# A change to a kernel

A Trainium2 kernel in raw Bass. Each change is traced through the code before it is run; then its result is given, and at the end why.

## The inputs

The reference program's inputs, by name, type and shape:

~~~text
L0_attn_a_x: float32 [8, 512, 256]
L0_attn_a_Wq: float32 [256, 256]
L0_attn_a_bq: float32 [256]
L0_attn_a_Wk: float32 [256, 256]
L0_attn_a_bk: float32 [256]
L0_attn_a_Wv: float32 [256, 256]
L0_attn_a_bv: float32 [256]
L0_attn_a_Wo: float32 [256, 256]
L0_attn_a_bo: float32 [256]
L0_attn_b_scale1: float32 [256]
L0_attn_b_scale2: float32 [256]
L0_attn_b_wq: float32 [256, 256]
L0_attn_b_wk: float32 [256, 256]
L0_attn_b_wv: float32 [256, 256]
L0_attn_b_wg1: float32 [16, 256]
L0_attn_b_bg1: float32 [16]
L0_attn_b_wg2: float32 [256, 16]
L0_attn_b_bg2: float32 [256]
L0_attn_b_wog: float32 [256, 256]
L0_attn_b_bog: float32 [256]
L0_attn_b_wo: float32 [256, 256]
L0_attn_b_w_gate: float32 [1024, 256]
L0_attn_b_w_up: float32 [1024, 256]
L0_attn_b_w_down: float32 [256, 1024]
L0_ffn_router_w: float32 [16, 256]
L0_ffn_router_b: float32 [16]
L0_ffn_w1: float32 [1024, 256]
L0_ffn_b1: float32 [1024]
L0_ffn_w2: float32 [256, 1024]
L0_ffn_b2: float32 [256]
~~~

## The kernel

This version passes the check below. Parts that the changes do not touch are left out, as marked.

~~~python
from contextlib import ExitStack
import concourse.bass as bass
from concourse import mybir
ALU = mybir.AluOpType
ACT = mybir.ActivationFunctionType
AX_X = mybir.AxisListType.X
F32 = mybir.dt.float32
F32R = mybir.dt.float32r
BF16 = mybir.dt.bfloat16
P = 128
B, L, D = 8, 512, 256
H, DH = 16, 16
NC = D // P
NT = L // P
HU = P // DH
NPAIR = HU // 2
NMS = NPAIR * NT
# ... lines 18 to 39 left out
assert sum(map(len, SCORES_AT)) == NMS
def tasks_of(b_last, g):
    if not b_last:
        return TASKS[g]
    return [t for t in TASKS[g] if t in (("V", "O0", "mx", "O1") if g == 0 else ("O0", "O1"))]
def per_batch(kinds):
    return sum(t in kinds for g in (0, 1) for t in TASKS[g])
def constant_wait(eng, const):
    eng.wait_ge(const["ready"], const["count"])
class Link:
    def __init__(self, eng, sem, const):
        self.eng, self.sem, self.const, self.base, self.n = eng, sem, const, 0, 0
    def __call__(self, ins, alone=False):
        ins.then_inc(self.sem, 1)
        self.n += 1
        self.eng.wait_ge(self.sem, self.base + self.n)
        if alone:
            tiny = self.const["tiny"]
            self.eng.tensor_copy(tiny[:, 1:2], tiny[:, 0:1])
    def enter(self, i, per):
        self.start, self.per = self.n + self.base, per
        self.base, self.n = self.start + per * i, 0
    def leave(self, times):
        assert self.n == self.per, (self.n, self.per)
        self.base, self.n = self.start + self.per * times, 0
def attention(nc, ctx, dram, sb, ps, sem, const):
    xT = sb("xT", [P, NC, L], F32)
    q_st = [sb(f"q_st{i}", [P, NPAIR, L], F32R) for i in range(2)]
    k_st = [sb(f"k_st{i}", [P, NPAIR, L], F32R) for i in range(2)]
    qk_hi = [sb(n, [P, L], F32R) for n in ("q_hi", "k_hi")]
    qk_lo = [sb(n, [P, L], F32R) for n in ("q_lo", "k_lo")]
    def parts_of(w):
        return (first[0:2], first[2:4]) if isinstance(w, int) and w == 1 else (qk_hi, qk_lo)
    vz = [sb(f"vz{i}", [P, NT, HU, OR], F32) for i in range(2)]
    pT = [sb(f"pT{i}", [P, 2, L], F32) for i in range(PT_BUFS)]
    oT = [sb(f"oT{i}", [P, L], F32) for i in range(2)]
    mean_sb = [sb(f"mean{i}", [HU, L], F32) for i in range(2)]
    m_hi = sb("m_hi", [HU, L], F32R)
    m_lo = sb("m_lo", [HU, L], F32R)
    sp_u = sb("sp_u", [HU, L], F32)
    w_q = [sb(f"wq_a{i}", [P, NC, D], F32R) for i in range(2)]
    w_k = [sb(f"wk_a{i}", [P, NC, D], F32R) for i in range(2)]
    w_v = sb("wv_a", [P, NC, D], F32)
    sb("below_weights", [P, WEIGHTS_END], F32)
    x_in = sb("x_in", [P, NT, D], F32)
    with ExitStack() as own:
        own.enter_context(nc.sbuf_tensor("oa_first", [P, 2 * NT, D], F32))
        first = [own.enter_context(nc.sbuf_tensor(f"first{n}", [P, L], F32R)) for n in range(4)]
    oa = sb("oa", [P, B * NT, D], F32)
    xn = sb("xn", [P, NT, D], F32)
    xT_hi = sb("xT_hi", [P, NC, L], F32R)
    xT_lo = sb("xT_lo", [P, NC, L], F32R)
    xT_parts = (xT_hi, xT_lo)
    mx = sb("mx", [P, NT, HU], F32)
    ksum = sb("ksum", [P, 2], F32)
    kmean = sb("kmean", [P, HU], F32)
    kmean_w = [sb(f"kmean_w{i}", [P, P], F32R) for i in range(2)]
    spars = sb("spars", [P, L], F32)
    race = sb("race", [P, PADS + L], F32)
    top8 = sb("top8", [P, 8], F32)
    sel = sb("sel", [P, L], F32)
    selT = sb("selT", [P, NT, P], F32)
    rden = sb("rden", [P, NT, HG], F32)
    stat = sb("stat", [P, NT, 6], F32)
    mv = sb("mv", [P, NT, 2], F32)
    ve = sb("ve", [P, NT], F32)
    rstd = sb("rstd", [P, NT], F32)
    stage = [oa[:, NC * n:NC * (n + 1), :] for n in range(3)]
    w_o = [sb(f"wo_a{i}", [P, NC, D], F32R) for i in range(2)]
    bq = sb("bq", [P, NC], F32)
    bk = sb("bk", [P, NC], F32)
    bkL = sb("bkL", [P, NC], F32)
    bv_all = sb("bv_all", [P, D], F32)
    bo_all = sb("bo_all", [P, D], F32)
    head_of = sb("head_of", [P, HU], F32)
    ident, minus_half = const["ident"], const["minus_half"]
    bank = [ps[:, k, :] for k in range(8)]
    o_bank, misc = bank[6], bank[7]
    w_in, w_ready = sem("w_in"), sem("w_ready")
    stage_in = [sem(f"stage_in{n}") for n in range(3)]
    x_loaded, x_next, xn_ready = sem("x_loaded"), sem("x_next"), sem("xn_ready")
    var_ready, rstd_ready = sem("var_ready"), sem("rstd_ready")
    xT_ready, xT_split = sem("xT_ready"), sem("xT_split")
# ... lines 123 to 129 stand in the diff
    sT_done, exp_done, pT_free = sem("sT_done"), sem("exp_done"), sem("pT_free")
    oT_ready = sem("oT_ready")
    task_done, task_free = sem("task_done"), sem("task_free")
    m_ready, m_in, sp_in = sem("m_ready"), sem("m_in"), sem("sp_in")
    sp_out = sem("sp_out")
    sel_ready, selT_done, selT_ready = sem("sel_ready"), sem("selT_done"), sem("selT_ready")
    pool_init, dve_init = sem("pool_init"), sem("dve_init")
    dve_link = sem("dve_link")
    NPRO = len(TASKS_FIRST)
    NTASK = sum(map(len, TASKS))
    def task_no(b, last, g, kind):
        names = [(g_, t) for g_ in (0, 1) for t in tasks_of(last, g_)]
        return NPRO + NTASK * b + names.index((g, kind))
    def stack_one(ld, w, which, j, buf, done):
        hi, lo = (parts[which] for parts in parts_of(w))
        for r, src in enumerate(((hi, hi, lo), (hi, lo, hi))[which]):
            for e in range(2):
                ld((q_st, k_st)[which][buf][64 * e + DH * r:64 * e + DH * r + DH, j, :].bitcast(F32),
                   src[(2 * j + e) * DH:(2 * j + e + 1) * DH, :].bitcast(F32), done)
    def sp(eng):
        ld = lambda out, in_, s: eng.dma_start(out, in_).then_inc(s, 16)
        ld(x_in[:, :, :], dram["x"][0].rearrange("(t p) c -> p t c", p=P), x_loaded)
        for n, name in enumerate(("Wq", "Wk", "Wo")):
            ld(stage[n], dram[name].rearrange("(c p) n -> p c n", p=P), stage_in[n])
        ld(w_v[:, :, :], dram["Wv"].rearrange("(c p) n -> p c n", p=P), w_in)
        ld(bv_all[:, :], dram["bv"].partition_broadcast(P), w_in)
        ld(bo_all[:, :], dram["bo"].partition_broadcast(P), w_in)
        def stack(w, pairs, buf):
# ... lines 158 to 165 stand in the diff
                for r, src in enumerate((m_hi, m_lo)):
                    at = 64 * e + 3 * DH + r
                    ld(q_st[buf][at:at + 1, :, :].bitcast(F32), src[e::2, :].bitcast(F32), m_in)
            ld(dram["spars"][bass.ds(w * HU, HU), :], sp_u[:, :], sp_out)
        eng.wait_ge(dve_init, 2)
        for w in range(2):
            if w:
                eng.wait_ge(pool_init, 7)
            eng.wait_ge(lo_ready, 2 * w + 2)
            stack(w, range(NPAIR // 2 if w else NPAIR), w)
        m_rows(0, 0)
        stack(1, range(NPAIR // 2, NPAIR), 1)
        def step(b, g, last):
            u = 2 * b + g
            if not last:
                eng.wait_ge(lo_ready, 2 * (u + 2) + 2)
                eng.wait_ge(sT_done, NMS * u + NMS // 2)
                stack(u + 2, range(NPAIR // 2), g)
            if not (last and g == 1):
                m_rows(u + 1, 1 - g)
            if not last:
                eng.wait_ge(sT_done, NMS * u + NMS)
                stack(u + 2, range(NPAIR // 2, NPAIR), g)
        with eng.Fori(0, B - 1) as b:
            step(b, 0, False)
            step(b, 1, False)
        step(B - 1, 0, True)
        eng.wait_ge(sp_out, 16 * 2 * B)
        ld(spars[:, :], dram["spars"][:, :], sp_in)
        step(B - 1, 1, True)
    def pool(eng):
        g = nc.gpsimd
        g.memset(head_of[:, :], 1.0).then_inc(pool_init, 1)
        eng.wait_ge(pool_init, 1)
        g.affine_select(out=head_of[:, :], in_=head_of[:, :], compare_op=ALU.is_ge, fill=0.0,
                        base=0, pattern=[[-DH, HU]], channel_multiplier=1).then_inc(pool_init, 1)
        eng.wait_ge(pool_init, 2)
        g.affine_select(out=head_of[:, :], in_=head_of[:, :], compare_op=ALU.is_ge, fill=0.0,
                        base=DH - 1, pattern=[[DH, HU]], channel_multiplier=-1).then_inc(pool_init, 1)
        def power(i):
            eng.wait_ge(var_ready, i + 1)
            g.tensor_tensor(rstd[:, :], ve[:, :], minus_half[:, 0:NT], ALU.pow).then_inc(rstd_ready, 1)
        power(0)
        for buf in range(2):
            g.memset(vz[buf][:, :, :, DH:OR], 1.0).then_inc(pool_init, 1)
# ... lines 211 to 223 stand in the diff
        def layer_norm(i):
            if isinstance(i, int):
                eng.wait_ge(x_loaded, 16)
            else:
                eng.wait_ge(x_next, 16 * i)
            for t in range(NT):
                last = v.bn_stats(stat[:, t, :], x_in[:, t, :])
            link(last, alone=True)
            for t in range(NT):
                last = v.bn_aggr(mv[:, t, :], stat[:, t, :])
            link(last)
            v.tensor_scalar(ve[:, :], mv[:, :, 1], LN_EPS, None, ALU.add).then_inc(var_ready, 1)
        def normalise(i):
            eng.wait_ge(rstd_ready, i + 1)
            for t in range(NT):
                last = v.tensor_scalar(xn[:, t, :], x_in[:, t, :], mv[:, t, 0:1], rstd[:, t:t + 1],
                                       ALU.subtract, ALU.mult)
            last.then_inc(xn_ready, 1)
        def split_x(no, i):
            c = no
            eng.wait_ge(xT_ready, i + 1)
            link(v.tensor_copy(xT_hi[:, c, :], xT[:, c, :]))
            v.tensor_tensor(xT_lo[:, c, :], xT[:, c, :], xT_hi[:, c, :].bitcast(F32),
                            ALU.subtract).then_inc(xT_split, 1)
        def low(which, w, g):
            bias = (bq, bk)[which]
            eng.wait_ge(hi_ready, 2 * w + which + 1)
            hi, lo = parts_of(w)
            v.scalar_tensor_tensor(lo[which][:, :], misc[:, :], bias[:, g:g + 1],
                                   hi[which][:, :].bitcast(F32), ALU.add,
                                   ALU.subtract).then_inc(lo_ready, 1)
            if which == 0:
                return
            link(v.tensor_reduce(ksum[:, 0:1], misc[:, :], AX_X, ALU.add))
            link(v.tensor_tensor(ksum[:, 1:2], ksum[:, 0:1], bkL[:, g:g + 1], ALU.add))
            link(v.tensor_scalar(kmean[:, :], head_of[:, :], ksum[:, 1:2], 1.0 / L, ALU.mult, ALU.mult))
            link(v.tensor_copy(kmean_w[0][:, 0:HU], kmean[:, :]))
            v.tensor_tensor(kmean_w[1][:, 0:HU], kmean[:, :], kmean_w[0][:, 0:HU].bitcast(F32),
                            ALU.subtract).then_inc(kmean_ready, 1)
        def values(g, no):
            eng.wait_ge(task_done, no + 1)
            for gr in range(HU // HG):
                out = vz[g][:, :, gr * HG:(gr + 1) * HG, 0:DH]
                cols = slice(gr * HG * DH, (gr + 1) * HG * DH)
                src = misc[:, :].rearrange("p (t c) -> p t c", t=NT)[:, :, cols].rearrange(
                    "p t (h d) -> p t h d", d=DH)
                bias = bv_all[:, g * P:(g + 1) * P][:, cols].rearrange("p (h d) -> p h d", d=DH)
                last = v.tensor_tensor(out, src, bias.unsqueeze(1).to_broadcast([P, NT, HG, DH]), ALU.add)
            return last
        def score_max(n, i):
            j, qt = divmod(i, NT)
            eng.wait_ge(s_done, n + 1)
            at = 2 * (n % 3) if isinstance(n, int) and n < NMS else 0
            v.tensor_reduce(mx[:, qt, 2 * j:2 * j + 2], ps[:, at:at + 2, :], AX_X, ALU.max).then_inc(max_done, 1)
        def maxima(w, no, par):
            eng.wait_ge(task_done, no + 1)
            if not (isinstance(w, int) and w == 0):
                eng.wait_ge(m_in, 64 * w)
                eng.wait_ge(sp_out, 16 * w)
            link(v.tensor_scalar(m_hi[:, :], misc[0:HU, :], -1.0, None, ALU.mult))
            v.scalar_tensor_tensor(m_lo[:, :], misc[0:HU, :], -1.0, m_hi[:, :].bitcast(F32),
                                   ALU.mult, ALU.subtract)
            eng.wait_ge(mean_ready, w + 1)
            v.tensor_tensor(sp_u[:, :], misc[0:HU, :], mean_sb[par][:, :],
                            ALU.subtract).then_inc(m_ready, 1)
        def outputs(b, g, gr, no):
            eng.wait_ge(task_done, no + 1)
            src = misc[:, :].rearrange("p (t h c) -> p t h c", t=NT, h=HG)
            link(v.reciprocal(rden[:, :, :], src[:, :, :, DH]))
            at = g * P + gr * HG * DH
            out = oa[:, bass.ts(b, NT), at:at + HG * DH].rearrange("p t (h d) -> p t h d", h=HG)
            v.tensor_tensor(out, src[:, :, :, 0:DH],
                            rden[:, :, :].unsqueeze(3).to_broadcast([P, NT, HG, DH]),
                            ALU.mult).then_inc(task_free, 1)
        def split_weight(n, w, scale):
            eng.wait_ge(stage_in[n], 16)
            link(v.tensor_scalar(w[0][:, :, :], stage[n], scale, None, ALU.mult))
            return v.scalar_tensor_tensor(w[1][:, :, :], stage[n], scale, w[0][:, :, :].bitcast(F32),
                                          ALU.mult, ALU.subtract)
        layer_norm(0)
# ... lines 304 to 311 left out
        split_weight(1, w_k, 1.0).then_inc(w_ready, 1)
        v.memset(q_st[0][:, :, :].bitcast(F32), 0.0).then_inc(dve_init, 1)
        for t in kmean_w:
            v.memset(t[:, :].bitcast(F32), 0.0)
        eng.wait_ge(pool_init, 3)
        low(0, 0, 0)
        low(1, 0, 0)
        v.memset(o_bank[:, :], 0.0)
        v.memset(rden[:, :, :], 1.0).then_inc(pT_free, PT_BUFS)
        v.memset(mean_sb[1][:, :], 0.0).then_inc(exp_done, 1)
        v.memset(sp_u[:, :], 0.0).then_inc(task_free, 1)
        v.memset(race[:, 0:PADS], BIG)
        eng.wait_ge(pool_init, 5)
        values(0, TASKS_FIRST.index("V")).then_inc(v_ready, 1)
        low(0, 1, 1)
        low(1, 1, 1)
        for i in range(NMS):
            score_max(i, i)
        split_weight(2, w_o, 1.0)
        maxima(0, TASKS_FIRST.index("mx"), 0)
        def step(b, g, last):
            u = 2 * b + g
            n = 0
            todo = tasks_of(last, g)
            for m in range(NMS):
                scores = 0 if last and g == 1 else len(SCORES_AT[m])
                if last and g == 1 and m in (0, AT["O0"] + 1):
                    choose(range(ROUNDS)[:ROUNDS // 2] if m == 0 else range(ROUNDS)[ROUNDS // 2:])
                if scores:
                    score_max(NMS * (u + 1) + n, n)
                if not last and g == 0 and m == 0:
                    layer_norm(b + 1)
                if not last and g == 0 and m == 1:
                    normalise(b + 1)
                for t in todo:
                    if AT[t] != m:
                        continue
                    no = task_no(b, last, g, t)
                    if t == "V":
                        values(1 - g, no).then_inc(v_ready, 1)
                    elif t[0] == "X":
                        split_x(int(t[1]), 2 * (b + 1) + int(t[1]))
                    elif t in "QK":
                        low("QK".index(t), u + 2, g)
                    elif t[0] == "O":
                        outputs(b, g, int(t[1]), no)
                    elif t == "mx":
                        maxima(u + 1, no, 1 - g)
                if scores == 2:
                    score_max(NMS * (u + 1) + n + 1, n + 1)
                n += scores
        def choose(rounds):
            if rounds[0] == 0:
                eng.wait_ge(sp_in, 16)
                link(v.tensor_scalar(race[:, PADS:], spars[:, ::-1], -1.0, None, ALU.mult))
            for _ in rounds:
                link(v.max(top8[:, :], race[:, :]))
                link(v.match_replace(race[:, :], top8[:, :], race[:, :], GONE))
            if rounds[-1] == ROUNDS - 1:
                v.tensor_scalar(sel[:, :], race[:, PADS:][:, ::-1], GONE, None,
                                ALU.not_equal).then_inc(sel_ready, 1)
        with eng.Fori(0, B - 1) as b:
            link.enter(b, DVE_LINKS)
            step(b, 0, False)
            step(b, 1, False)
            link.leave(B - 1)
        step(B - 1, 0, True)
        step(B - 1, 1, True)
        eng.wait_ge(selT_done, 1)
        v.tensor_copy(selT[:, :, :], bank[0][:, :].rearrange("p (t r) -> p t r", t=NT)).then_inc(selT_ready, 1)
        return link
    def act(eng):
        a = nc.scalar
        a.dma_start(bq[:, :], dram["bq"]).then_inc(w_in, 16)
        a.dma_start(bk[:, :], dram["bk"]).then_inc(w_in, 16)
        def x_out(c, no):
            eng.wait_ge(task_done, no + 1)
            a.activation(xT[:, c, :], misc[:, :], ACT.Copy).then_inc(xT_ready, 1)
        def high(which, w, g, no):
            bias = (bq, bk)[which]
# ... lines 392 to 398 stand in the diff
            eng.wait_ge(task_done, no + 1)
            a.activation(mean_sb[par][:, :], misc[0:HU, :], ACT.Copy).then_inc(mean_ready, 1)
        def o_out(u, gr):
            eng.wait_ge(pT_free, PT_BUFS + NMS * u + NMS // 2 * (gr + 1))
            a.activation(oT[gr][:, :], o_bank[:, :], ACT.Copy).then_inc(oT_ready, 1)
        def exps(u, m):
            n = NMS * u + m
            eng.wait_ge(sT_done, n + 1)
            eng.wait_ge(pT_free, n + 1)
            a.activation(pT[m % PT_BUFS][:, :, :], ps[:, 2 + 2 * (m % 2):4 + 2 * (m % 2), :],
                         ACT.Exp).then_inc(exp_done, 1)
        x_out(0, 0)
        x_out(1, 1)
        eng.wait_ge(w_ready, 1)
        for w in range(2):
            high(0, w, w, TASKS_FIRST.index(f"Q{w}"))
            high(1, w, w, TASKS_FIRST.index(f"K{w}"))
            mean_out(w, TASKS_FIRST.index(f"mean{w}"))
        def step(b, g, last):
            u = 2 * b + g
            todo = tasks_of(last, g)
            for m in range(NMS):
                exps(u, m)
                if m == 0:
                    o_out(u - 1, 1)
                for t in todo:
                    if AT[t] != m:
                        continue
                    no = task_no(b, last, g, t)
                    if t[0] == "X":
                        x_out(int(t[1]), no)
                    elif t in "QK":
                        high("QK".index(t), u + 2, g, no)
                    elif t == "mean":
                        mean_out(g, no)
                    elif t == "O0":
                        o_out(u, 0)
        with eng.Fori(0, B - 1) as b:
            step(b, 0, False)
            step(b, 1, False)
        step(B - 1, 0, True)
        step(B - 1, 1, True)
        o_out(2 * B - 1, 1)
    def pe(eng):
        t_ = nc.tensor
        def x_task(c):
            for t in range(NT):
                last = t_.transpose(misc[:, t * P:(t + 1) * P], xn[:, t, c * P:(c + 1) * P], ident[:, :])
            last.then_inc(task_done, 1)
        def qk_task(which, g):
            w = (w_q, w_k)[which]
            n = 0
            for c in range(NC):
                for i, k in PASSES:
                    last = t_.matmul(misc[:, :], w[i][:, c, g * P:(g + 1) * P], xT_parts[k][:, c, :],
                                     start=n == 0, stop=n == NC * len(PASSES) - 1)
                    n += 1
            last.then_inc(task_done, 1)
        def v_task(g):
            for t in range(NT):
                for c in range(NC):
                    last = t_.matmul(misc[:, t * P:(t + 1) * P], xT[:, c, t * P:(t + 1) * P],
                                     w_v[:, c, g * P:(g + 1) * P], start=c == 0, stop=c == NC - 1)
            last.then_inc(task_done, 1)
        def mean_task(w):
            for n, (i, k) in enumerate(PASSES):
                last = t_.matmul(misc[:, :], kmean_w[i][:, :], parts_of(w)[k][0][:, :],
                                 start=n == 0, stop=n == len(PASSES) - 1)
            last.then_inc(task_done, 1)
        def mx_task():
            for t in range(NT):
                last = t_.transpose(misc[0:HU, t * P:(t + 1) * P], mx[:, t, :], ident[:, :])
            last.then_inc(task_done, 1)
        def o_task(gr):
            n = O_ROWS
            for t in range(NT):
                last = t_.transpose(misc[:, t * P:t * P + n], oT[gr][0:n, t * P:(t + 1) * P],
                                    ident[0:n, 0:n])
            last.then_inc(task_done, 1)
        def scores(n, i, buf):
            j, qt = divmod(i, NT)
            at = 0
            if isinstance(n, int) and n < NMS:
                at = 2 * (n % 3)
                if n >= 3:
                    eng.wait_ge(max_done, n - 2)
            else:
                eng.wait_ge(max_done, n)
            for e in range(2):
                last = t_.matmul(bank[at + e][:, :],
                                 q_st[buf][64 * e:64 * e + 3 * DH, j, qt * P:(qt + 1) * P],
                                 k_st[buf][64 * e:64 * e + 3 * DH, j, :], start=True, stop=True)
            last.then_inc(s_done, 1)
        def scores_T(m, buf):
            j, kt = divmod(m, NT)
            for e in range(2):
                last = t_.matmul(bank[2 + 2 * (m % 2) + e][:, :],
                                 k_st[buf][64 * e:64 * e + 64, j, kt * P:(kt + 1) * P],
                                 q_st[buf][64 * e:64 * e + 64, j, :], start=True, stop=True)
            last.then_inc(sT_done, 1)
        def product(m, g, e):
            j, kt = divmod(m, NT)
            h = 2 * j + e
            at = QUAD * (h % HG)
            ins = t_.matmul(o_bank[at:at + OR, :], vz[g][:, kt, h, :], pT[m % PT_BUFS][:, e, :],
                            start=kt == 0, stop=kt == NT - 1, tile_position=(0, at))
            if e:
                ins.then_inc(pT_free, 1)
        eng.wait_ge(const["ready"], const["count"])
        eng.wait_ge(xn_ready, 1)
        x_task(0)
        eng.wait_ge(xT_ready, 1)
        x_task(1)
        eng.wait_ge(xT_ready, 2)
        eng.wait_ge(w_ready, 1)
        eng.wait_ge(xT_split, 2)
        qk_task(0, 0)
        eng.wait_ge(w_ready, 2)
        eng.wait_ge(lo_ready, 1)
        qk_task(1, 0)
        eng.wait_ge(kmean_ready, 1)
        mean_task(0)
        eng.wait_ge(mean_ready, 1)
        v_task(0)
        eng.wait_ge(v_ready, 1)
        qk_task(0, 1)
        eng.wait_ge(lo_ready, 3)
        qk_task(1, 1)
        eng.wait_ge(kmean_ready, 2)
        mean_task(1)
# ... lines 529 to 537 stand in the diff
        mx_task()
        eng.wait_ge(m_in, 64)
        scores_T(0, 0)
        def step(b, g, last):
            u = 2 * b + g
            n = 0
            todo = tasks_of(last, g)
            for m in range(NMS):
                at = "" if last and g == 1 else SCORES_AT[m]
                n = next_scores(u, g, n, "a" in at)
                if m < NMS - 1:
                    eng.wait_ge(exp_done, NMS * u + m + 1)
                    scores_T(m + 1, g)
                elif not (last and g == 1):
                    eng.wait_ge(exp_done, NMS * u + m + 1)
                    eng.wait_ge(m_in, 64 * (u + 2))
                    scores_T(0, 1 - g)
                if m != NMS - 1:
                    for t in todo:
                        if AT[t] == m:
                            task(b, last, g, t)
                eng.wait_ge(exp_done, NMS * u + m + 2)
                if m == 0:
                    eng.wait_ge(v_ready, u + 1)
                if m % (NMS // 2) == 0:
                    eng.wait_ge(oT_ready, 2 * u + m // (NMS // 2) + 1)
                n = next_scores(u, g, n, "b" in at)
                product(m, g, 0)
                n = next_scores(u, g, n, "c" in at)
                product(m, g, 1)
                if m == NMS - 1:
                    task(b, last, g, "O1")
        def next_scores(u, g, n, now):
# ... lines 571 to 577 stand in the diff
            u = 2 * b + g
            todo = tasks_of(last, g)
            at = todo.index(t)
            prev = todo[at - 1] if at else "O1"
            if prev[0] == "O":
                eng.wait_ge(task_free, 2 * u + (2 if at else 1))
            elif prev == "V":
                eng.wait_ge(v_ready, u + 2)
            elif prev == "X0":
                eng.wait_ge(xT_ready, 2 * (b + 1) + 1)
            elif prev == "X1":
                eng.wait_ge(xT_ready, 2 * (b + 1) + 2)
            elif prev == "Q":
                eng.wait_ge(lo_ready, 2 * (u + 2) + 1)
            elif prev == "K":
                eng.wait_ge(kmean_ready, u + 3)
            elif prev == "mean":
                eng.wait_ge(mean_ready, u + 3)
            elif prev == "mx":
                eng.wait_ge(m_ready, u + 2)
            if t == "V":
                v_task(1 - g)
            elif t[0] == "X":
                if t == "X0":
                    eng.wait_ge(xn_ready, b + 2)
                x_task(int(t[1]))
            elif t in "QK":
                eng.wait_ge(xT_split, 2 * (b + 2))
                qk_task("QK".index(t), g)
            elif t == "mean":
                eng.wait_ge(kmean_ready, u + 3)
                mean_task(u + 2)
            elif t == "mx":
                eng.wait_ge(max_done, NMS * (u + 2))
                mx_task()
            else:
                gr = int(t[1])
                eng.wait_ge(oT_ready, 2 * u + gr + 2)
                o_task(gr)
        eng.wait_ge(m_ready, 1)
        with eng.Fori(0, B - 1) as b:
            step(b, 0, False)
            step(b, 1, False)
        step(B - 1, 0, True)
        step(B - 1, 1, True)
        eng.wait_ge(sel_ready, 1)
        for t in range(NT):
            last = t_.transpose(bank[0][:, t * P:(t + 1) * P], sel[:, t * P:(t + 1) * P], ident[:, :])
        last.then_inc(selT_done, 1)
    return locals()
def project(nc, dram, sb, ps, sem, const, A):
    xi = [A["x_in"], sb("x_in2", [P, NT, D], F32)]
    om = [A["xn"], sb("xn2", [P, NT, D], F32)]
    hi = [A["xT_hi"], sb("xT_hi2", [P, NC, L], F32R)]
    lo = [A["xT_lo"], sb("xT_lo2", [P, NC, L], F32R)]
    oa, selT, bo_all, w_o, ident = A["oa"], A["selT"], A["bo_all"], A["w_o"], const["ident"]
    x_in, x_biased = sem("p_x_in"), sem("p_x_biased")
    masked, tr_done, hi_ready, lo_ready = sem("p_masked"), sem("p_tr_done"), sem("p_hi"), sem("p_lo")
    prod_done, x1_ready, x1_out = sem("p_prod"), sem("p_x1_ready"), sem("p_x1_out")
    def sp(eng):
        with eng.Fori(0, B // 2) as i:
            eng.wait_ge(x1_out, 32 * (i + 1))
            for p in range(2):
                eng.dma_start(xi[p][:, :, :], dram["x_tiles"][:, bass.ts(2 * i + p, NT), :]).then_inc(x_in, 16)
            for p in range(2):
                eng.wait_ge(x1_ready, 2 * i + p + 1)
                eng.dma_start(dram["x1_tiles"][:, bass.ts(2 * i + p, NT), :], xi[p][:, :, :]).then_inc(x1_out, 16)
        eng.wait_ge(x1_out, 32 + 16 * B)
    def dve(eng):
        v = nc.vector
        v.memset(const["tiny"][:, 0:1], 0.0).then_inc(x1_out, 32)
        with eng.Fori(0, B // 2) as i:
            for p in range(2):
                b = 2 * i + p
                v.tensor_tensor(om[p][:, :, :].rearrange("p t (h d) -> p t h d", h=H),
                                oa[:, bass.ts(b, NT), :].rearrange("p t (h d) -> p t h d", h=H),
                                selT[:, :, bass.ts(b, H)].unsqueeze(3).to_broadcast([P, NT, H, DH]),
                                ALU.mult).then_inc(masked, 1)
            for p in range(2):
                b = 2 * i + p
                for c in range(NC):
# ... lines 659 to 661 left out
                    v.tensor_tensor(lo[p][:, c, :], ps[:, 2 * p + c, :], hi[p][:, c, :].bitcast(F32),
                                    ALU.subtract).then_inc(lo_ready, 1)
            for p in range(2):
                b = 2 * i + p
                eng.wait_ge(x_in, 32 * (i + 1))
# ... lines 667 to 675 left out
    def pe(eng):
        t_ = nc.tensor
        eng.wait_ge(A["selT_ready"], 1)
        with eng.Fori(0, B // 2) as i:
# ... lines 680 to 686 left out
            for p in range(2):
                eng.wait_ge(lo_ready, NC * (2 * i + p + 1))
# ... lines 689 to 700 left out
T8 = B
# ... lines 702 to 725 left out
def block_part(nc, dram, sb, ps, sem, const):
# ... lines 727 to 777 left out
    x_in, x_out = sem("b_x_in"), sem("b_x_out")
# ... lines 779 to 785 left out
    for name, ws in (("w1", w1), ("w_gate", w_gate), ("w_up", w_up)):
        for c in range(NC):
            pieces.append((dram[name][c * P:(c + 1) * P, :], HID, [t[:, c, :] for t in ws]))
    for name, ws in (("w2", w2), ("w_down", w_down)):
        for k in range(2):
            rows = dram[name][k * NM // 2 * P:(k + 1) * NM // 2 * P, :].rearrange("(m p) n -> p m n", p=P)
            pieces.append((rows, HID, [t[:, k * NM // 2:(k + 1) * NM // 2, :] for t in ws]))
    for name, ws in (("wq", w_q), ("wk", w_k), ("wv", w_v), ("wog", w_og), ("wo", w_o)):
        pieces.append((dram[name].rearrange("(c p) n -> p c n", p=P), NC * D, [t[:, :, :] for t in ws]))
    for name, ws in (("rw", w_r), ("wg1", w_g1)):
        pieces.append((dram[name].rearrange("(c p) n -> p c n", p=P), NC * NE, [t[:, :, 0:NE] for t in ws]))
    pieces.append((dram["wg2"], D, [t[0:NE, :] for t in w_g2]))
# ... lines 798 to 804 left out
    small = [(t[:, :], dram[name]) for name, t in
             (("b1", b1), ("bg2", bg2), ("s1", s1), ("s2", s2), ("rb", rb), ("bg1", bg1))]
    small += [(t[:, :], dram[name].partition_broadcast(P)) for name, t in (("b2", b2_all), ("bog", bog_all))]
# ... lines 808 to 834 left out
    def sp(eng):
        def ld(out, in_, s):
            eng.dma_start(out, in_).then_inc(s, 16)
        eng.wait_ge(*const["a_done"])
        def load(i):
            for e in range(2):
                ld(x[0][e * PB:(e + 1) * PB, :, :], dram["x1_blocks"][e, bass.ts(i, PB), :, :], x_in)
        def store(j):
            eng.wait_ge(F[1]["out"], j + 1)
            for e in range(2):
                ld(dram["out_blocks"][e, bass.ts(j, PB), :, :], tok[0][e * PB:(e + 1) * PB, :, :], x_out)
        load(0)
        with eng.Fori(1, NBLK) as i:
# ... lines 848 to 852 left out
    def pool(eng):
# ... lines 854 to 866 left out
        def power(src, dst, half, wait, done, i):
            eng.wait_ge(wait, i + 1)
            g.tensor_tensor(dst, src, half, ALU.pow).then_inc(done, 1)
# ... lines 870 to 886 left out
        def hand_over(i):
            if not (isinstance(i, int) and i == 0):
                eng.wait_ge(F[1]["out"], i)
            g.tensor_tensor(x[1][:, :, :], x[0][:, :, :], y[:, :, :], ALU.add).then_inc(G["xy"], 1)
        def low_h(i, s, m, S, done):
            eng.wait_ge(S[done], NM * i + m + 1)
# ... lines 893 to 904 left out
    def run(eng, parts, link=None, per=0):
# ... lines 906 to 908 left out
        with eng.Fori(1, NBLK) as i:
# ... lines 910 to 919 left out
    def dve(eng):
# ... lines 921 to 954 left out
        def low(i, s, S, scale=None):
# ... lines 956 to 960 left out
        def add_down(i, s, S, out=None):
# ... lines 962 to 968 left out
        def ffn_ln(i, s):
            if s == 0:
                eng.wait_ge(x_in, 32 * (i + 1))
                if not isinstance(i, int):
# ... lines 973 to 996 left out
        def f1_end(j):
            eng.wait_ge(F[1]["biased"], j + 1)
            if isinstance(j, int):
# ... lines 1000 to 1078 left out
        def o_rms(i):
            if not (isinstance(i, int) and i == 0):
                eng.wait_ge(F[1]["tr"], NC * i)
            rms_norm(i, sq_rows, tok[1], G)
        def gated(j, m):
            eng.wait_ge(G["silu"], NM * j + m + 1)
            eng.wait_ge(G["up"], NM * j + m + 1)
            buf = hf[1][m % 2][:, :]
            v.tensor_tensor(buf, ps[:, RING[1] + 1, :], buf, ALU.mult).then_inc(G["pd"], 1)
# ... lines 1088 to 1090 left out
            v.tensor_copy(h[1][m % 2][0][:, :], buf).then_inc(G["hh"], 1)
# ... lines 1092 to 1109 left out
        def high(i, s, S, scale=None):
# ... lines 1111 to 1169 left out
    def pe(eng):
# ... lines 1171 to 1186 left out
        def rows(ws, done):
            for t in range(NT):
# ... lines 1189 to 1195 left out
                if t % 2:
                    last.then_inc(done, 1)
# ... lines 1198 to 1304 left out
def build(nc, dram):
    ctx = ExitStack()
    with ctx:
        sb = lambda name, shape, dt: ctx.enter_context(nc.sbuf_tensor(name, shape, dt))
        sem = lambda name: ctx.enter_context(nc.semaphore(name))
# ... lines 1310 to 1318 left out
        with arena:
            A = attention(nc, ctx, dram, sb_a, ps, sem, const)
            A2 = project(nc, dram, sb_a, ps, sem, const, A)
        const["units_done"] = (A["task_free"], 1 + 2 * 2 * B)
        const["a_done"] = (A2["x1_out"], 32 + 16 * B)
        second = lambda name, shape, dt: ctx.enter_context(nc.sbuf_tensor(name, shape, dt))
        BB = block_part(nc, dram, second, ps, sem, const)
# ... lines 1326 to 1370 left out
def kernel(**inputs):
# ... lines 1372 to 1376 left out
    arrays, dram = {}, {}
    for key, name in _NAMES.items():
# ... lines 1379 to 1387 left out
        dram[key] = nc.dram_tensor(f"in_{key}_dram", a.shape, _mybir.dt.from_np(a.dtype), kind="ExternalInput").ap()
    out = nc.dram_tensor("out_dram", (B, L, D), F32, kind="ExternalOutput").ap()
    x1 = nc.dram_tensor("x1_dram", (B, L, D), F32).ap()
    dram["spars"] = nc.dram_tensor("spars_dram", (B * H, L), F32).ap()
    dram["x_tiles"] = dram["x"].rearrange("b (t p) c -> p (b t) c", p=P)
    dram["x1_tiles"] = x1.rearrange("b (t p) c -> p (b t) c", p=P)
    dram["x1_blocks"] = x1.rearrange("(t e) l c -> e l t c", e=2)
    dram["out_blocks"] = out.rearrange("(t e) l c -> e l t c", e=2)
    build(nc, dram)
    r = _run(nc, [arrays], core_ids=[0])
    return r.results[0]["out_dram"]
~~~

## The check

Each version is built for the chip and then run in the instruction-level simulator with its race detector on. The run must end, and the outputs must be finite and agree with the reference within bounds. A version can fail by a data race, a semaphore race, a deadlock, NaN or inf, wrong values, a read of memory that it has not written, or a refusal by the build. The simulator fills memory that was never written with NaN and refuses most reads of bytes that still belong to an earlier tile.

## Change 1, to the kernel above

~~~diff
--- before.py
+++ after.py
@@ -123,7 +123,8 @@
     hi_ready, lo_ready = sem("hi_ready"), sem("lo_ready")
     st_in = [sem(f"st_in{j}") for j in range(NPAIR)]
     st_first = [sem(f"st_first{j}") for j in range(NPAIR)]
-    st_pool = {j: sem(f"st_pool{j}") for j in range(NPAIR // 2, NPAIR)}
+    k_first = [sem(f"k_first{j}") for j in range(NPAIR)]
+    k_in = [sem(f"k_in{j}") for j in range(NPAIR)]
     kmean_ready, mean_ready = sem("kmean_ready"), sem("mean_ready")
     v_ready = sem("v_ready")
     s_done, max_done = sem("s_done"), sem("max_done")
@@ -158,8 +159,6 @@
             done = st_first if isinstance(w, int) and w == 0 else st_in
             for j in pairs:
                 stack_one(ld, w, 0, j, buf, done[j])
-                if not (isinstance(w, int) and w == 0 and j >= NPAIR // 2):
-                    stack_one(ld, w, 1, j, buf, done[j])
         def m_rows(w, buf):
             eng.wait_ge(m_ready, w + 1)
             for e in range(2):
@@ -211,13 +210,23 @@
         g.memset(q_st[1][:, :, :].bitcast(F32), 0.0).then_inc(pool_init, 1)
         g.memset(k_st[1][:, :, :].bitcast(F32), 1.0).then_inc(pool_init, 1)
         eng.wait_ge(dve_init, 2)
-        eng.wait_ge(lo_ready, 2)
-        for j in range(NPAIR // 2, NPAIR):
-            stack_one(lambda out, in_, s: g.dma_start(out, in_).then_inc(s, 16), 0, 1, j, 0, st_pool[j])
-        with eng.Fori(0, B - 1) as b:
+        def stack(w, pairs):
+            for j in pairs:
+                stack_one(lambda out, in_, s: g.dma_start(out, in_).then_inc(s, 16), w, 1, j, w % 2,
+                          (k_in if w else k_first)[j])
+        for w in range(2):
+            eng.wait_ge(lo_ready, 2 * w + 2)
+            stack(w, range(NPAIR))
+        for b in range(B - 1):
             eng.wait_ge(xn_ready, b + 1)
-            g.dma_start(x_in[:, :, :], dram["x_tiles"][:, bass.ts(b + 1, NT), :]).then_inc(x_next, 16)
+            g.dma_start(x_in[:, :, :], dram["x_tiles"][:, (b + 1) * NT:(b + 2) * NT, :]).then_inc(x_next, 16)
             power(b + 1)
+            for u in (2 * b, 2 * b + 1):
+                eng.wait_ge(lo_ready, 2 * (u + 2) + 2)
+                eng.wait_ge(sT_done, NMS * u + NMS // 2)
+                stack(u + 2, range(NPAIR // 2))
+                eng.wait_ge(sT_done, NMS * u + NMS)
+                stack(u + 2, range(NPAIR // 2, NPAIR))
     def dve(eng):
         v = nc.vector
         link = Link(eng, dve_link, const)
@@ -392,7 +401,8 @@
             eng.wait_ge(task_done, no + 1)
             if which == 0 and not isinstance(w, int):
                 for j in range(NPAIR):
-                    eng.wait_ge(st_in[j], 16 * 12 * (w - 1))
+                    eng.wait_ge(st_in[j], 16 * 6 * (w - 1))
+                    eng.wait_ge(k_in[j], 16 * 6 * (w - 1))
             a.activation(parts_of(w)[0][which][:, :], misc[:, :], ACT.Identity,
                          bias=bias[:, g:g + 1]).then_inc(hi_ready, 1)
         def mean_out(par, no):
@@ -529,9 +539,8 @@
         for i in range(NMS):
             if i % NT == 0:
                 j = i // NT
-                eng.wait_ge(st_first[j], 16 * (6 if j in st_pool else 12))
-                if j in st_pool:
-                    eng.wait_ge(st_pool[j], 16 * 6)
+                eng.wait_ge(st_first[j], 16 * 6)
+                eng.wait_ge(k_first[j], 16 * 6)
             scores(i, i, 0)
         eng.wait_ge(mean_ready, 2)
         eng.wait_ge(max_done, NMS)
@@ -571,7 +580,8 @@
             if not now:
                 return n
             if n % NT == 0:
-                eng.wait_ge(st_in[n // NT], 16 * 12 * (u + 1))
+                eng.wait_ge(st_in[n // NT], 16 * 6 * (u + 1))
+                eng.wait_ge(k_in[n // NT], 16 * 6 * (u + 1))
             scores(NMS * (u + 1) + n, n, 1 - g)
             return n + 1
         def task(b, last, g, t):
~~~

### Trace

1. Hunks in order.
   - Semaphores: `st_pool` (two entries) goes; `k_first[j]` and `k_in[j]` come, one per pair.
   - sp `stack`: only `stack_one(ld, w, 0, j, ...)` stays, so SP writes `q_st` alone.
   - pool: `stack(w, pairs)` issues every `k_st` DMA. `Fori` becomes a Python `range(B - 1)`. The x load takes a plain slice, and two units of k stacking follow each `power(b + 1)`.
   - act `high`: waits `st_in` and `k_in` at `16 * 6 * (w - 1)`.
   - pe prologue: waits `st_first[j]` and `k_first[j]` at 96.
   - pe `next_scores`: waits `st_in` and `k_in` at `16 * 6 * (u + 1)`.

2. Counts. `stack_one` runs three sources times two `e`, so 6 DMAs of +16, or 96 per pair and unit. NPAIR = 4, NMS = 16. Unit 0 goes to `k_first`: 96 meets the prologue wait. Units 1 and up go to `k_in`: after unit w it holds 96·w. PE in step u = 0 needs 96·1, and in step u = 13 needs 96·14. The last stacked unit is u + 2 = 15 (b = 6, u = 13), giving 96·15, which `next_scores` at u = 14 wants. The sums agree, also for `st_in`, which now gets only the q half.

3. Can a `k_in[j]` wait for 96·(u+1) be met by increments of unit u+2? Pool issues unit u+2 after `eng.wait_ge(lo_ready, 2 * (u + 2) + 2)`. That count comes from `low(1, u+2)`, which waits `hi_ready`. The Q increment of `hi_ready` for u+2 follows ACT's waits on all `k_in[j]` and `st_in[j]` at 96·(u+1). So unit u+1 has landed in full before any unit u+2 increment. For unit 2, ACT waits 96, which is unit 1. No mixed increments.

4. Sources of the DMAs. `parts_of(w)` with a Python int: w = 0 gives `qk_hi`, w = 1 gives `first`, and w = 2..15 gives `qk_hi`. Elsewhere in the loops w is a register and also takes `qk_hi`, so the names agree. `qk_hi[1]` is rewritten only after ACT's `which == 0` wait in the same ACT stream. For w = 2 that wait covers only unit 1, but unit 0's reads ended before the prologue scores, which waited `k_first`, and Q2's task runs later on PE. `first` lies 8 KiB into `oa` (2·NT·D·4 bytes), that is in batches 2 and 3. Their first overwrite, `outputs(2, ...)`, comes after PE waited `k_in` and `st_in` for unit 1. `stage` ends at 6 KiB, below `first`. These close.

5. Write-after-read on `k_st[w % 2]` in the loop. Unit u+2 reuses buffer u % 2, the same as g. The first half is issued after `sT_done >= 16u + 8`, when `scores_T` for j = 0, 1 is complete. The second half follows `16u + 16`. The ordinary scores of unit u are issued in step u−1, before those transposed scores, and the Trainium skill says matmuls complete in program order. Closed by `eng.wait_ge(sT_done, NMS * u + NMS // 2)`.

6. Does Pool now block the others? At b = 0 Pool waits `xn_ready >= 1`, loads x and waits `var_ready >= 2`. DVE gives that in `layer_norm(1)` of step (0, 0), which needs the x load just issued. Then unit 2's stack waits `lo_ready >= 6`, which needs the x split, Q and K of step (0, 0). These need `rstd_ready`, already given by `power(1)`. Unit 3 waits `lo_ready >= 8` and then `sT_done` 24 and 32, all made in step (0, 1). During that step PE needs only unit 2, stacked earlier.
   At b = 1 the x load comes after `sT_done >= 32`. DVE waits for it at m = 0 of step (1, 0), while PE reaches 32 in step (0, 1) without that layer norm. A later prefetch costs time but makes no cycle. At b = 6 the last stacks wait for `sT_done` 16·13 + 16, which the loop gives. No deadlock appears.

7. The x load. `dram["x_tiles"][:, (b + 1) * NT:(b + 2) * NT, :]` names the same rows as `bass.ts(b + 1, NT)`. The overwrite of `x_in` is held by `xn_ready`; DVE reads after `x_next >= 16 * i`. `rstd` is rewritten in `power(b + 1)` only after `xn_ready >= b + 1`. Closed.

8. Initial fills under the prologue DMAs. For `k_st[0]`, Pool waits `dve_init >= 2`. One increment is the printed `q_st[0]` fill; the other stands in left-out lines. Pool's earlier stack of j = 2, 3 had the same wait, as had SP's stack of `k_st[0]`.
   For `k_st[1]`, the fill is Pool's own `g.memset(k_st[1][:, :, :].bitcast(F32), 1.0).then_inc(pool_init, 1)`. Counting increments: `head_of` three, `vz` two, `q_st[1]` the sixth, `k_st[1]` the seventh. Before the change SP stacked `k_st[1]` behind `if w: eng.wait_ge(pool_init, 7)`. SP keeps that wait, now for `q_st[1]` only. Does Pool have one?

9. Pool's waits between the fill and the w = 1 DMAs are `dve_init >= 2`, `lo_ready >= 2` and `lo_ready >= 4`. Do any imply `pool_init >= 7`? `lo_ready` 3 and 4 are `low(0, 1, 1)` and `low(1, 1, 1)` on DVE. Before them DVE waits `pool_init` 3 and then 5, and 5 covers only the two `vz` fills. ACT's and PE's printed prologue waits do not name `pool_init`. `dve_init` is raised before that wait for 5. The left-out DVE lines 304 to 311 cannot be read; no printed line links counts 6 or 7 to Pool's wait.

10. Is queue order enough? The Trainium skill's GPSIMD page says that completion gates what waits on the instruction's semaphore and does not hold back the next Pool instruction, and that the eight cores run on independently. The DMA page has two of the Q7 cores make the descriptors and the SDMA engines then write through their own ports. So these pages leave open whether a core filling, say, partitions 112–127 is still at work when the DMA writes rows 64 + 16·r. The same function shows the discipline: `eng.wait_ge(pool_init, 1)` and `(pool_init, 2)` stand between its own instructions on `head_of`. The fill of ones and the DMA of k rows write the same bytes of partitions 0–47 and 64–111 of `k_st[1]`, with no completion wait between them. In time the fill is probably long over, since two units of projection lie between, so the values would likely be right; what is missing is the ordering.

11. Operand legality: the new gpsimd DMAs copy F32 views to F32 views between SBUF partitions, the form already used for unit 0. Semaphores grow by about six.

12. Weighing. Counts, buffer reuse and the Pool schedule hold. The one hole is the fill of `k_st[1]` against the w = 1 DMAs: moving those DMAs from SP to Pool left their `pool_init >= 7` wait behind. A race detector that orders Pool's fill only by its semaphore would report a write-write race in the prologue. If it counts Pool's issue order before its own DMA as completion, the version would pass. The forecast is a data race, with that doubt kept.

Verdict before the run: it fails with a data race (chance of passing: 37 in 100).

### Result

The version failed with a data race.

~~~text
RaceCondition: Single-core race (core 0)
WRITE(k_st1) without proper synchronization with prior op WRITE(k_st1) which is Pool instruction #18, but this WRITE is only synchronized with Pool instructions through #16. The current op is SDMA packets on SWDGE queue 0 (qPoolDynamic) engines 0,1,2,3,4,5,6,7,8,9,10,11,12,13,14,15 (#24 on engine 0).
Prior Instruction I-337 :  PL Memset out=[dt.float32@k_st1_set:[[2048, 128], [1, 2048]]] mode=Const constant=1065353216  update:S[pool_init]++1
Current Instruction I-365 :  PL DMACopy wait:S[lo_ready]>=4 out=[dt.float32@k_st1_set:[[2048, 16], [1, 512]]] in=[dt.float32@first1_set:[[512, 16], [1, 512]]] queue=qPoolDynamic mode=Copy oob_is_err=True cce_op=AluOpType.bypass single_packet=False ant_dge_precooked=False  update:S[k_in0]+=16
~~~

## Trying a fix

Steps 8 to 10 found this. I-337 is the `k_st[1]` fill, Pool #18; I-365 is the first unit 1 DMA, reading `first1` and raising `k_in0`. Its `lo_ready` wait at 4 proves Pool only through #16, matching `pool_init` 5. Pool needs SP's wait for 7.

~~~diff
--- before.py
+++ after.py
@@ -217,4 +217,6 @@
         for w in range(2):
             eng.wait_ge(lo_ready, 2 * w + 2)
+            if w:
+                eng.wait_ge(pool_init, 7)
             stack(w, range(NPAIR))
         for b in range(B - 1):
~~~

The `k_st[1]` fill raises `pool_init` to 7, and the new wait now stands between that completion and all unit 1 k DMAs, whichever pair they serve. All seven increments are issued earlier on Pool and need nothing that follows, so no cycle arises. Unit 0 keeps its `dve_init` wait. The remaining risk is a second fault behind this early stop, in the unrolled Pool loop or a left-out line; the counts of `k_in` and `k_first` add up. Chance of passing: 87 in 100.

The patched version passed the check.

The patched version passed, so the added wait closes the reported race, and the counts and the unrolled Pool schedule hold in the check; it was not run on a chip. The patch cures the fault: k stacking stays on Pool, and only the unit 1 DMAs and what follows them on Pool wait for the fill. The same wait before `for w in range(2):` would also cover them, but would hold unit 0 as well.

## Why change 1 failed

The deciding rule comes from the message, and the GPSIMD page of the Trainium skill agrees: completion gates what waits on the instruction's semaphore and does not hold back the next Pool instruction. Before the change, SP's `if w:` / `eng.wait_ge(pool_init, 7)` protected the k rows of unit 1. On a chip the Q and K projections of units 0 and 1 must end before `lo_ready` reaches 4, so the fill has likely ended by then; not run, so harm is unclear.

The trace in hindsight. The forecast was right. Steps 8 to 10 decided it: the count of seven increments, the lost `pool_init` wait, and the rule on Pool completion. One example in step 10 is off the mark: the k DMAs never write partitions 112–127, so a core still filling those would not clash; the clash is on partitions 0–47 and 64–111, as the same step says further on. The doubt in step 12, whether Pool's issue order counts as completion for its own DMA, is settled: the checker does not count it. Steps 8 and 9 rested partly on left-out lines: the second `dve_init` increment, and whether the hidden DVE lines wait on `pool_init`; the result shows none that ordered this pair. The patched version ran with the same counts and Pool schedule, so no deadlock lay there.

To carry over. When DMAs move from one issuing queue to another, list every wait the old queue made before them that guards the bytes they read or write and find each on the new queue, or another wait or an explicit drain there that covers it, even where the new queue's own engine wrote the bytes: to the checker, Pool's issue order does not complete its memset.
